# Attention phase: the weighting of gathered values split between VectorE and GpSimd, and the wait for reloading the local indices

A Trainium2 kernel in raw Bass, reviewed for correctness before it was run.

## The reference

~~~python
import numpy as np
import jax
import jax.numpy as jnp
def _softmax(x, axis=-1):
    return jax.nn.softmax(x, axis=axis)
def _gelu(x):
    return jax.nn.gelu(x, approximate=True)
def _silu(x):
    return jax.nn.silu(x)
def _sigmoid(x):
    return jax.nn.sigmoid(x)
def _layernorm(x, axis=-1, eps=1e-05):
    m = jnp.mean(x, axis=axis, keepdims=True)
    v = jnp.var(x, axis=axis, keepdims=True)
    return (x - m) / jnp.sqrt(v + eps)
def _scatter_add(tgt, idx, src, axis=0):
    return tgt.at[idx].add(src)
def _segment_sum(src, seg, n):
    return jax.ops.segment_sum(src, seg, n)
kernel_name = 'mk_gnn_ffn_d1_gnn_r8_d9da6f'
def setup_inputs(seed: int=0):
    np.random.seed(seed)
    _w = jnp.asarray
    def _rec_inputs():
        import jax
        import jax.numpy as jnp
        _gk = jax.random.key(seed)
        x = -0.0003713 + 1 * jax.random.normal(jax.random.fold_in(_gk, 1), (6250, 256), jnp.float32)
        src = jax.random.randint(jax.random.fold_in(_gk, 2), (200000,), 0, 6250, jnp.int32)
        dst = jnp.minimum((6250 * jax.random.uniform(jax.random.fold_in(_gk, 3), (200000,)) ** 2.0).astype(jnp.int32), 49999)
        _o = jnp.argsort(dst, stable=True)
        src = src[_o]
        dst = dst[_o]
        return (x, src, dst)
    x, src, dst = _rec_inputs()
    def _L0_gnn_setup():
        import jax, jax.numpy as jnp
        import numpy as np
        N = 6250
        M = 100000
        H = 8
        DK = 32
        DV = 32
        DE = 256
        INV_SQRT_DK = float(1.0 / np.sqrt(DK))
        key = jax.random.key(seed)
        k0, k1, k2, k3 = jax.random.split(key, 4)
        x = jax.random.normal(k0, (N, DE), dtype=jnp.float32)
        edge_index = jax.random.randint(k1, (2, M), 0, N, dtype=jnp.int64)
        qkv_out = (2 * DK + DV) * H
        W_qkv = jax.random.normal(k2, (qkv_out, DE), dtype=jnp.float32) / np.sqrt(DE).astype(np.float32)
        b_qkv = jnp.zeros((qkv_out,), dtype=jnp.float32)
        W_ff = jax.random.normal(k3, (DE, DV * H), dtype=jnp.float32) / np.sqrt(DV * H).astype(np.float32)
        b_ff = jnp.zeros((DE,), dtype=jnp.float32)
        return {'x': x, 'edge_index': edge_index, 'W_qkv': W_qkv, 'b_qkv': b_qkv, 'W_ff': W_ff, 'b_ff': b_ff}
    _L0_gnn_all = _L0_gnn_setup()
    _L0_gnn_in = {k: v for k, v in _L0_gnn_all.items() if k in ('W_qkv', 'b_qkv', 'W_ff', 'b_ff')}
    del _L0_gnn_all
    def _L0_ffn_setup():
        import jax, jax.numpy as jnp
        import numpy as np
        E = 8
        K = 2
        D = 256
        H = 512
        DOUT = 256
        EPS = 1e-05
        key = jax.random.key(seed)
        ks = jax.random.split(key, 9)
        s = 0.02
        return {'x': jax.random.normal(ks[0], (4, 1024, D), jnp.float32), 'gamma': 1.0 + 0.05 * jax.random.normal(ks[1], (D,), jnp.float32), 'beta': 0.05 * jax.random.normal(ks[2], (D,), jnp.float32), 'Wr': 0.01 * jax.random.normal(ks[3], (D, E), jnp.float32), 'br': jnp.zeros((E,), jnp.float32), 'W1': s * jax.random.normal(ks[4], (E, D, H), jnp.float32), 'b1': s * jax.random.normal(ks[5], (E, H), jnp.float32), 'W2': s * jax.random.normal(ks[6], (E, H, DOUT), jnp.float32), 'b2': s * jax.random.normal(ks[7], (E, DOUT), jnp.float32)}
    _L0_ffn_all = _L0_ffn_setup()
    _L0_ffn_in = {k: v for k, v in _L0_ffn_all.items() if k in ('gamma', 'beta', 'Wr', 'br', 'W1', 'b1', 'W2', 'b2')}
    del _L0_ffn_all
    return {'x': x, 'src': src, 'dst': dst, 'L0_gnn_W_qkv': _L0_gnn_in['W_qkv'], 'L0_gnn_b_qkv': _L0_gnn_in['b_qkv'], 'L0_gnn_W_ff': _L0_gnn_in['W_ff'], 'L0_gnn_b_ff': _L0_gnn_in['b_ff'], 'L0_ffn_gamma': _L0_ffn_in['gamma'], 'L0_ffn_beta': _L0_ffn_in['beta'], 'L0_ffn_Wr': _L0_ffn_in['Wr'], 'L0_ffn_br': _L0_ffn_in['br'], 'L0_ffn_W1': _L0_ffn_in['W1'], 'L0_ffn_b1': _L0_ffn_in['b1'], 'L0_ffn_W2': _L0_ffn_in['W2'], 'L0_ffn_b2': _L0_ffn_in['b2']}
def reference(x, src, dst, L0_gnn_W_qkv, L0_gnn_b_qkv, L0_gnn_W_ff, L0_gnn_b_ff, L0_ffn_gamma, L0_ffn_beta, L0_ffn_Wr, L0_ffn_br, L0_ffn_W1, L0_ffn_b1, L0_ffn_W2, L0_ffn_b2):
    import jax
    import jax.numpy as jnp
    def _L0_gnn_ref(x, edge_index, W_qkv, b_qkv, W_ff, b_ff):
        import jax, jax.numpy as jnp
        import numpy as np
        N = 6250
        M = 100000
        H = 8
        DK = 32
        DV = 32
        DE = 256
        INV_SQRT_DK = float(1.0 / np.sqrt(DK))
        senders, receivers = (edge_index[0], edge_index[1])
        qkv = x @ W_qkv.T + b_qkv
        Q = qkv[:, :DK * H].reshape(N, H, DK)
        K = qkv[:, DK * H:2 * DK * H].reshape(N, H, DK)
        V = qkv[:, 2 * DK * H:].reshape(N, H, DV)
        att = jnp.einsum('mhd,mhd->mh', Q[receivers], K[senders]) * INV_SQRT_DK
        seg_max = jax.ops.segment_max(att, receivers, num_segments=N)
        e = jnp.exp(att - jax.lax.stop_gradient(seg_max)[receivers])
        denom = jax.ops.segment_sum(e, receivers, num_segments=N)[receivers]
        attention = jnp.where(denom > 0, e / denom, jnp.zeros_like(e))
        out = jax.ops.segment_sum(attention[:, :, None] * V[senders], receivers, num_segments=N)
        return out.reshape(N, H * DV) @ W_ff.T + b_ff
    def _L0_ffn_ref(x, gamma, beta, Wr, br, W1, b1, W2, b2):
        import jax, jax.numpy as jnp
        import numpy as np
        E = 8
        K = 2
        D = 256
        H = 512
        DOUT = 256
        EPS = 1e-05
        mu = jnp.mean(x, axis=-1, keepdims=True)
        var = jnp.mean(jnp.square(x - mu), axis=-1, keepdims=True)
        xn = (x - mu) * jax.lax.rsqrt(var + EPS) * gamma + beta
        logits = jnp.einsum('bsd,de->bse', xn, Wr) + br
        top_vals, top_idx = jax.lax.top_k(logits, K)
        w = jax.nn.softmax(top_vals, axis=-1)
        w_full = jnp.einsum('bsk,bske->bse', w, jax.nn.one_hot(top_idx, E, dtype=w.dtype))
        y = jnp.zeros(x.shape[:-1] + (DOUT,), x.dtype)
        for e in range(E):
            h = jax.nn.gelu(jnp.einsum('bsd,dh->bsh', xn, W1[e]) + b1[e], approximate=False)
            y_e = jnp.einsum('bsh,hd->bsd', h, W2[e]) + b2[e]
            y = y + y_e * w_full[..., e, None]
        return y
    edge_index = jnp.stack([src, dst])
    x = x + _L0_gnn_ref(_layernorm(x, axis=-1), edge_index, L0_gnn_W_qkv, L0_gnn_b_qkv, L0_gnn_W_ff, L0_gnn_b_ff)
    x = x + _L0_ffn_ref(_layernorm(x, axis=-1)[None], L0_ffn_gamma, L0_ffn_beta, L0_ffn_Wr, L0_ffn_br, L0_ffn_W1, L0_ffn_b1, L0_ffn_W2, L0_ffn_b2)[0]
    return x
_drawn_inputs = setup_inputs
def setup_inputs(seed=0):
    import zlib
    import numpy as np
    out = dict(_drawn_inputs(seed))
    spreads = {'L0_gnn_b_qkv': (0.0, 0.1), 'L0_gnn_b_ff': (0.0, 0.1), 'L0_ffn_br': (0.0, 0.1)}
    factors = {'L0_ffn_gamma': 6.267, 'L0_ffn_beta': 5.122, 'L0_ffn_b1': 8.0, 'L0_ffn_b2': 4.454}
    for name, (base, spread) in spreads.items():
        noise = np.random.default_rng([zlib.crc32(name.encode()), seed]).standard_normal(out[name].shape)
        drawn = base * np.exp(spread * noise) if base else spread * noise
        out[name] = jnp.asarray(drawn.astype(out[name].dtype))
    for name, factor in factors.items():
        out[name] = (out[name] * factor).astype(out[name].dtype)
    return out
~~~

## The kernel before

This version passed the check below.

Parts that the change does not touch are left out, as marked.

~~~python
from contextlib import ExitStack
import concourse.bass as bass
from concourse import mybir
ALU = mybir.AluOpType
ACT = mybir.ActivationFunctionType
F32 = mybir.dt.float32
BF16 = mybir.dt.bfloat16
I32 = mybir.dt.int32
X = mybir.AxisListType.X
P = 128
NODES = 6250
EDGES = 200000
D = 256
HEADS = 8
DH = D // HEADS
KC = D // P
BLOCKS = -(-NODES // P)
ROWS = BLOCKS * P
TILES = -(-EDGES // P)
PAD_TILE = TILES
GV = 4
GROUPS = -(-((TILES + BLOCKS - 1 + BLOCKS * (GV - 1)) // GV) // 4) * 4
VISITS = GROUPS * GV
VC = -(-(VISITS + 8) // P)
VPAD = VC * P
BATCH = 16
BATCHES = VISITS // BATCH
STEPS = BATCH // 2
RING_STEPS = 2 * STEPS
LAG = STEPS + STEPS // 2
W = HEADS + D
HOLD = -(-VISITS // BATCH // 8) * 8
ROWTAB = 2 * HEADS * (BATCH + 1) + 2 * BATCH + 2
BIG = 1.0e30
SB = 7
ST = BLOCKS // SB
EXPERTS = 8
HID = 512
HC = HID // P
EPS = 1e-5
TOP = 2
PAIR = 2 * P
PAIRS = -(-(ROWS * TOP + EXPERTS * (PAIR - 1)) // PAIR)
PAIRS = PAIRS - 1 if ROWS * TOP + EXPERTS * (PAIR - 1) < PAIRS * PAIR else PAIRS
PLACES = 2 * PAIRS
NOWHERE = 1 << 20
SCALE = float(DH) ** -0.5
assert ST * SB == BLOCKS and VISITS % (2 * BATCH) == 0 and D == HEADS * DH
class Core:
# ... lines 50 to 52 left out
    def sem(self, name):
        return self.stack.enter_context(self.nc.semaphore(name))
# ... lines 55 to 67 left out
def tensors(nc, stack):
    def sb(name, shape, dt):
        return stack.enter_context(nc.sbuf_tensor(name, shape, dt))
    def ps(name, shape, dt):
        return stack.enter_context(nc.psum_tensor(name, shape, dt))
# ... lines 73 to 127 left out
def phase_project(nc, core, d):
    with ExitStack() as st:
# ... lines 130 to 145 left out
        with nc.Block() as block:
# ... lines 147 to 188 left out
            def _(act):
                def split_queries(t):
                    for part, src, source_done in ((0, None, "qkv"), (1, rest1, "r1"), (2, rest2, "r2")):
                        for j in range(SB):
                            n = t * SB + j
                            act.wait_ge(s[source_done], n + 1)
                            source = qkv[:, j, 0:D] if src is None else src[:, j, :]
                            wait_here(act, core)
                            act.copy(core.q_parts[:, bass.ds((n * 3 + part) * D, D)],
# ... lines 198 to 202 left out
                def second(t):
                    for j in range(SB):
                        act.wait_ge(s["tp"], t * SB + j + 1)
                        need(act, s["qkvp"], t * SB)
                        act.copy(xhT[:, j, :, :], tp[j % 2][:, :, 0:P]).then_inc(s["xhT"], 1)
                    if not isinstance(t, int) or t > 0:
                        split_queries(t - 1)
                rounds(act, first, second)
                split_queries(ST - 1)
            @block.gpsimd
            def _(pool):
                def second(t):
                    for part in range(2):
                        for j in range(SB):
# ... lines 217 to 220 left out
                            need(pool, s[("q2", "q3")[part]], t * SB)
                            src = rest1[:, j, :] if part else qkv[:, j, 0:D]
                            dst = rest2 if part else rest1
                            pool.tensor_tensor(dst[:, j, :], src, core.q_parts[:, bass.ds((n * 3 + part) * D, D)],
                                               ALU.subtract).then_inc(s[("r1", "r2")[part]], 1)
                rounds(pool, lambda t: None, second)
            @block.tensor
            def _(pe):
                def second(t):
                    for j in range(SB):
                        n = t * SB + j
                        pe.wait_ge(s["xh"], n + 1)
                        need(pe, s["xhT"], n if j == 0 else n - 1)
                        for k in range(KC):
                            mm = pe.transpose(tp[j % 2][:, k, 0:P], xh[:, j, k * P:(k + 1) * P], core.ident[:, :])
                        mm.then_inc(s["tp"], 1)
                    for j in range(SB):
                        n = t * SB + j
                        pe.wait_ge(s["xhT"], n + 1)
                        need(pe, s["qkv"], n if j == 0 else (n - 1 if j == 1 else n - 2))
                        for lo, hi in ((0, 512), (512, 768)):
                            for k in range(KC):
# ... lines 243 to 246 left out
def phase_route(nc, core, d):
# ... lines 248 to 250 left out
    with ExitStack() as st:
# ... lines 252 to 256 left out
        visit_i = sb("r_visit_i", [P, VC], I32)
        visit = sb("r_visit", [P, VC], F32)
        below = sb("r_below", [P, NB1, full + 1], F32)
        cnt = sb("r_cnt", [P, NB1], F32)
        T = sb("r_T", [P, NB1], F32)
# ... lines 262 to 299 left out
        with nc.Block() as block:
# ... lines 301 to 312 left out
            def _(sp):
                dst_first = d["edges"][:, P:P + 1]
                sp.wait_ge(padded, 1)
                sp.dma_start(first[:, 0:full].unsqueeze(2),
                             dst_first[0:full * P, :].rearrange("(p c) o -> p c o", c=full),
                             allow_slow_non_contiguous=True).then_inc(first_in, 16)
# ... lines 319 to 321 left out
                sp.wait_ge(ends_ready, 1)
                visits = d["ends_table"][1:VPAD + 1, :].rearrange("(c p) k -> p c k", p=P)
                sp.dma_start(visits, ends[:, :, :]).then_inc(ends_out, 16)
                sp.dma_start(d["ends_table"][0:1, :], before[:, :]).then_inc(ends_out, 16)
                sp.dma_start(d["block_table"].rearrange("(c p) -> p c", p=P).unsqueeze(2),
                             block_i[:, :].unsqueeze(2), allow_slow_non_contiguous=True).then_inc(ends_out, 16)
                sp.dma_start(d["begins_table"].rearrange("(c p) e -> p c e", p=P), begins[:, :, :]
                             ).then_inc(begins_out, 16)
# ... lines 330 to 332 left out
                sp.dma_start(prev[:, :, :], d["ends_table"][0:VISITS, :].rearrange("(b v) k -> b v k", v=BATCH)
                             ).then_inc(ends_in, 16)
                sp.dma_start(core.block_of[:, :].unsqueeze(2),
                             d["block_table"][0:VISITS].rearrange("(o g v) -> o g v", o=1, v=GV)[:, :, 0:1],
                             allow_slow_non_contiguous=True).then_inc(ends_in, 16)
# ... lines 338 to 363 left out
            def _(dve):
# ... lines 365 to 372 left out
                dve.tensor_copy(bound[:, :], bound_i[:, :])
                dve.tensor_copy(visit[:, :], visit_i[:, :])
                dve.memset(one[:, :], 1.0)
                then(dve.tensor_copy(firstf[:, :], first[:, :]))
                then(dve.tensor_tensor(below[:, :, :], firstf[:, :].unsqueeze(1).to_broadcast([P, NB1, full + 1]),
                                       bound[:, :].unsqueeze(2).to_broadcast([P, NB1, full + 1]), ALU.is_lt))
                dve.tensor_reduce(cnt[:, :], below[:, :, :], X, ALU.add).then_inc(step, 1)
                dve.wait_ge(cnt_ps, 1)
# ... lines 381 to 394 left out
                dve.tensor_tensor(steps[:, 2, 1:BLOCKS], T[:, 2:NB1], T[:, 1:BLOCKS], ALU.subtract)
                then(dve.tensor_tensor(ge[:, :, :], visit[:, :].unsqueeze(2).to_broadcast([P, VC, BLOCKS]),
                                       v0[:, :].unsqueeze(1).to_broadcast([P, VC, BLOCKS]), ALU.is_ge))
                for n, out in enumerate((vb, vt, vend)):
                    then(dve.tensor_tensor(tmp[:, :, :], ge[:, :, :],
                                           steps[:, n, :].unsqueeze(1).to_broadcast([P, VC, BLOCKS]), ALU.mult))
                    then(dve.tensor_reduce(out[:, :], tmp[:, :, :], X, ALU.add))
                then(dve.tensor_tensor(vt[:, :], vt[:, :], visit[:, :], ALU.add))
                then(dve.tensor_tensor(ok[:, :], vt[:, :], vend[:, :], ALU.is_le))
                then(dve.tensor_scalar(vt[:, :], vt[:, :], -float(PAD_TILE), None, ALU.add))
# ... lines 405 to 445 left out
                for way in range(2):
                    part = table[:, way * span:(way + 1) * span].rearrange("b (h v) -> b h v", h=HEADS)
                    edge = 0 if way == 0 else BATCH
                    dve.memset(part[:, :, edge:edge + 1], -BIG)
                    ins = dve.tensor_copy(part[:, :, 1 - way:BATCH + 1 - way],
                                          through[:, way, :].unsqueeze(1).to_broadcast([BATCHES, HEADS, BATCH]))
                ins.then_inc(table_ready, 1)
def batches(eng, body, total, after, before=2):
# ... lines 454 to 461 left out
    for B in range(before + 2 * loops, total + after):
        peeled(B)
def has(B, n, off):
    return B is None or 0 <= STEPS * B + n + off < STEPS * BATCHES
def phase_attention(nc, core, d):
    GROUP_STEPS = GV // 2
    SPAN = HEADS * (BATCH + 1)
    with ExitStack() as st:
        sb, ps = tensors(nc, st)
        kv_ring = sb("a_kv_ring", [P, 2 * RING_STEPS, 2 * D], F32)
        meta = sb("a_meta", [P, 2, 2 * BATCH], I32)
        begins = sb("a_begins", [P, 2, P + 1], F32)
        rows = sb("a_rows", [1, ROWTAB], F32)
        local = sb("a_local", [P, 2, BATCH], F32)
        onehot = sb("a_onehot", [P, 2, 2, P], BF16)
        onehotT = sb("a_onehotT", [P, 2, 2, P], BF16)
        onehot32 = sb("a_onehot32", [P, 2, 2, P], F32)
        prod = sb("a_prod", [P, 2, 2 * D], F32)
        att = sb("a_att", [P, 2, BATCH * HEADS], F32)
        scratch = sb("a_scratch", [P, 2 * SPAN], F32)
        fwd, diff = scratch[:, 0:P], scratch[:, P:2 * P]
        segmax = sb("a_segmax", [P, P], F32)
        ends = sb("a_ends", [1, 2, SPAN], F32)
        chain = scratch[0:1, :].rearrange("o (w k) -> o w k", w=2)
        carry = sb("a_carry", [1, 2, P], F32)
        drop = sb("a_drop", [1, 2, HEADS], F32)
        tp = [ps(f"a_tp{i}", [P, 8, P], BF16) for i in range(2)]
        q_edge = [ps(f"a_q_edge{i}", [P, 2 * D], F32) for i in range(2)]
        acc_ps = ps("a_acc", [P, 512], F32)
        turn = ps("a_turn", [P, 512], F32)
        small = ps("a_small", [P, 512], F32)
        p_ps = ps("a_p", [P, 512], F32)
        FIRST, CARRY, SCALES = 128, 256, 272
        row_in = [core.sem(f"a_row_in{i}") for i in range(RING_STEPS)]
        meta_in = [core.sem(f"a_meta_in{i}") for i in range(2)]
        begins_in = [core.sem(f"a_begins_in{i}") for i in range(2)]
        local_in = [core.sem(f"a_local_in{i}") for i in range(2)]
        rows_in = core.sem("a_rows_in")
        onehot_done, tp_done, onehotT_done, q_edge_done, prod_done, att_done, onehot32_done, pv_done, mm_done = (
            core.sem("a_" + n) for n in ("onehot", "tp", "onehotT", "q_edge", "prod", "att", "onehot32", "pv", "mm"))
        acc_done = core.sem("a_acc_done")
        turned, segmax_done, ends_done, carry_done, carried, diff_done, diff_turned, p_done, p_col_done = (
            core.sem("a_" + n) for n in ("turned", "segmax", "ends", "carry", "carried", "diff", "diff_turned", "p",
                                         "p_col"))
        own, scaled = core.sem("a_own"), core.sem("a_scaled")
        OWN = 6
        with nc.Block() as block:
            @block.sync
            def _(sp):
                def batch(at, rounds, c, B):
                    if has(B, 0, 0):
                        need(sp, prod_done, at(STEPS, -STEPS))
                        need(sp, onehot_done, at(STEPS, -STEPS))
                        sp.dma_start(meta[:, c, :], d["meta_table"][:, bass.ds(at(2 * BATCH), 2 * BATCH)]
                                     ).then_inc(meta_in[c], 16)
                    if has(B, 0, -STEPS):
                        need(sp, carry_done, at(1, -1))
                        sp.dma_start(rows[:, :], d["row_table"][bass.ds(at(1, -1), 1), :]).then_inc(rows_in, 16)
                    if has(B, 0, 0):
                        need(sp, diff_done, at(1, -1))
                        sp.dma_start(begins[:, c, :], d["begins_table"][bass.ds(at(BATCH), BATCH), :].unsqueeze(1)
                                     .to_broadcast([BATCH, HEADS, P + 1])).then_inc(begins_in[c], 16)
                    if has(B, 0, -STEPS):
                        need(sp, onehot32_done, at(STEPS, -2 * STEPS))
                        sp.dma_start(local[:, 1 - c, :], d["meta_table"][:, bass.ds(at(2 * BATCH, -BATCH), BATCH)]
                                     .bitcast(F32)).then_inc(local_in[1 - c], 16)
                batches(sp, batch, BATCHES, 2)
            @block.gpsimd
            def _(pool):
                last_row = pool.to_reg(ROWS - 1)
                def batch(at, rounds, c, B):
                    if not has(B, 0, 0):
                        return
                    need(pool, meta_in[c], 16 * (rounds + 1))
                    for n in range(STEPS):
                        slot = c * STEPS + n
                        need(pool, mm_done, at(STEPS, n - RING_STEPS + 1))
                        wait_here(pool, core)
                        for u in range(2):
                            pool.indirect_dma_start(
                                kv_ring[:, 2 * slot + u, :], None, d["kv_table"],
                                bass.IndirectOffsetOnAxis(ap=meta[:, c, 2 * n + u:2 * n + u + 1], axis=0),
                                bounds_check=last_row, oob_is_err=False).then_inc(row_in[slot], 16)
                batches(pool, batch, BATCHES, 2)
            @block.vector
            def _(dve):
                def product(at, rounds, c, n, B):
                    if not has(B, n, 0):
                        return
                    h, slot = n % 2, c * STEPS + n
                    need(dve, att_done, at(STEPS, n - 1))
                    need(dve, row_in[slot], 32 * (rounds + 1))
                    need(dve, q_edge_done, at(STEPS, n + 1))
                    dve.tensor_tensor(prod[:, h, :].rearrange("p (u k) -> p u k", u=2),
                                      q_edge[h][:, :].rearrange("p (u k) -> p u k", u=2),
                                      kv_ring[:, 2 * slot:2 * slot + 2, 0:D], ALU.mult).then_inc(prod_done, 1)
                def score(at, c, n, B):
                    if not has(B, n, -1):
                        return
                    m = (n - 1) % STEPS
                    cc = c if n else 1 - c
                    need(dve, prod_done, at(STEPS, n))
                    dve.tensor_reduce(att[:, cc, m * 2 * HEADS:(m + 1) * 2 * HEADS],
                                      prod[:, m % 2, :].rearrange("p (g k) -> p g k", k=DH), X,
                                      ALU.add).then_inc(att_done, 1)
                def in_visit_scans(pen, source, own_count):
                    dve.tensor_tensor_scan(fwd[:, :], pen[:, 0:P], source, -BIG, ALU.add, ALU.max).then_inc(own, 1)
                    dve.wait_ge(own, own_count)
                    return dve.tensor_tensor_scan(segmax[:, ::-1], pen[:, 1:P + 1][:, ::-1], fwd[:, ::-1], -BIG,
                                                  ALU.add, ALU.max)
                def maxima(at, rounds, c, n, B):
                    if n not in (1, 2, 3) or not has(B, 0, -STEPS):
                        return
                    rounds, c = (rounds if c else (rounds - 1)), 1 - c
                    pen, row = begins[:, c, :], rows
                    owned = lambda k: at(OWN, k - OWN)
                    if n == 1:
                        need(dve, turned, at(1))
                        need(dve, begins_in[c], 16 * (rounds + 1))
                        in_visit_scans(pen, turn[:, 0:P], owned(1)).then_inc(segmax_done, 1)
                    elif n == 2:
# ... lines 583 to 587 left out
                        dve.tensor_copy(back[:, :, 0:BATCH], small[0:1, FIRST:FIRST + P]
                                        .rearrange("o (v h) -> o h v", h=HEADS)).then_inc(own, 1)
                        dve.tensor_scalar(att[0:1, c, :], core.iota_bf[0:1, :], row[:, ROWTAB - 1:ROWTAB], None,
                                          ALU.is_equal)
                        dve.wait_ge(own, owned(2))
                        dve.tensor_tensor_scan(chain[:, 0, :], row[:, 0:SPAN], ends[:, 0, :], -BIG, ALU.add, ALU.max)
                        dve.tensor_tensor_scan(chain[:, 1, :][:, ::-1], row[:, SPAN:2 * SPAN][:, ::-1],
                                               ends[:, 1, :][:, ::-1], -BIG, ALU.add, ALU.max).then_inc(own, 1)
                        dve.wait_ge(own, owned(3))
                        by_head = chain[:, :, :].rearrange("o w (h v) -> o w v h", h=HEADS)
                        for way, first in ((0, 0), (1, 1)):
                            enter = row[:, 2 * SPAN + way * BATCH:2 * SPAN + (way + 1) * BATCH]
                            dve.tensor_tensor(carry[:, way, :].rearrange("o (v h) -> o v h", h=HEADS),
                                              by_head[:, way, first:first + BATCH, :],
                                              enter.unsqueeze(2).to_broadcast([1, BATCH, HEADS]), ALU.add)
                        dve.tensor_tensor(drop[:, 0, :], run[:, :, 0], by_head[:, 1, 0, :],
                                          ALU.subtract).then_inc(own, 1)
                        dve.wait_ge(own, owned(4))
                        dve.tensor_copy(run[:, :, 0], by_head[:, 0, BATCH, :])
                        dve.tensor_scalar(drop[:, 1, :], drop[:, 0, :], 0.0, row[:, ROWTAB - 2:ROWTAB - 1], ALU.min,
                                          ALU.mult).then_inc(carry_done, 1)
                    else:
                        need(dve, carried, at(1))
                        for way, e in ((0, 0), (1, P - 1)):
                            col = small[:, CARRY + way:CARRY + way + 1]
                            ins = dve.tensor_tensor(segmax[:, e:e + 1], col, segmax[:, e:e + 1], ALU.max)
                        ins.then_inc(own, 1)
                        dve.wait_ge(own, owned(5))
                        in_visit_scans(pen, segmax[:, :], owned(6)).then_inc(diff_scans, 1)
                        need(dve, diff_scans, at(1))
                        dve.tensor_tensor(diff[:, :], turn[:, 0:P], segmax[:, :], ALU.subtract).then_inc(diff_done, 1)
                diff_scans = core.sem("a_diff_scans")
                def load_block(at, n):
                    return dve.value_load(core.block_of[0:1, bass.ds(at(STEPS // 2, n // 2 - (LAG + 2) // 2), 1)],
                                          min_val=0, max_val=BLOCKS - 1)
                def add_group(at, n, B):
                    if n == 5 and has(B, n, -LAG):
                        blk = dve.value_load(core.block_of[0:1, bass.ds(at(STEPS // 2, -STEPS // 2), 1)],
                                             min_val=0, max_val=BLOCKS - 1)
                        need(dve, acc_done, at(STEPS // 2, -STEPS // 2))
                        need(dve, p_done, at(1))
                        wait_here(dve, core)
                        a = core.acc[:, bass.ds(blk * W, W)]
                        f = p_ps[:, P:P + HEADS]
                        sums, total = a[:, HEADS:W].rearrange("p (h k) -> p h k", h=HEADS), a[:, 0:HEADS]
                        dve.tensor_tensor(total, f, total, ALU.mult)
                        dve.tensor_tensor(sums, f.unsqueeze(2).to_broadcast([P, HEADS, DH]), sums,
                                          ALU.mult).then_inc(scaled, 1)
                    if n % 2 == 0 and has(B, n, -LAG - 1):
                        blk = load_block(at, n)
                        need(dve, mm_done, at(STEPS, n - LAG))
                        need(dve, acc_done, at(STEPS // 2, n // 2 - (LAG + 2) // 2))
                        need(dve, scaled, at(1) if n == 6 else at(1, -1))
                        wait_here(dve, core)
                        a = core.acc[:, bass.ds(blk * W, W)]
                        dve.tensor_tensor(a, acc_ps[:, 0:W], a, ALU.add).then_inc(acc_done, 1)
                def weigh(at, c, n, B):
                    if not has(B, n, -LAG):
                        return
                    slot = (c * STEPS + n - LAG) % RING_STEPS
                    m = slot % STEPS
                    need(dve, p_done, at(1) if n >= 4 else at(1, -1))
                    v = kv_ring[:, 2 * slot:2 * slot + 2, D:2 * D].rearrange("p u (g k) -> p u g k", k=DH)
                    p = p_ps[:, m * 2 * HEADS:(m + 1) * 2 * HEADS].rearrange("p (u g) -> p u g", u=2)
                    dve.tensor_tensor(v, p.unsqueeze(3).to_broadcast([P, 2, HEADS, DH]), v,
                                      ALU.mult).then_inc(pv_done, 1)
                def batch(at, rounds, c, B):
                    for n in range(STEPS):
                        maxima(at, rounds, c, n, B)
                        product(at, rounds, c, n, B)
                        score(at, c, n, B)
                        weigh(at, c, n, B)
                        add_group(at, n, B)
                dve.memset(ends[:, :, :], -BIG)
                batches(dve, batch, BATCHES, 2)
            @block.tensor
            def _(pe):
                def turn_one_hots(at, c, n, B, ahead):
                    if not has(B, n, ahead):
                        return
                    s = n + ahead
                    need(pe, onehot_done, at(STEPS, s + 1))
                    need(pe, onehotT_done, at(STEPS, s - 1))
                    for u in range(2):
                        mm = pe.transpose(tp[s % 2][:, u, :], onehot[:, s % 2, u, :], core.ident_bf[:, :])
                    mm.then_inc(tp_done, 1)
                def expand_queries(at, c, n, B, ahead):
                    if not has(B, n, ahead):
                        return
                    s = n + ahead
                    blk = pe.value_load(core.block_of[0:1, bass.ds(at(STEPS // 2, s // GROUP_STEPS), 1)],
                                        min_val=0, max_val=BLOCKS - 1)
                    need(pe, onehotT_done, at(STEPS, s + 1))
                    need(pe, prod_done, at(STEPS, s - 1))
                    for u in range(2):
                        for part in range(3):
                            mm = pe.matmul(q_edge[s % 2][:, u * D:(u + 1) * D], onehotT[:, s % 2, u, :],
                                           core.q_parts[:, bass.ds((blk * 3 + part) * D, D)],
                                           start=(part == 0), stop=(part == 2))
                    mm.then_inc(q_edge_done, 1)
                def sum_values(at, c, n, B):
                    if not has(B, n, -LAG - 1):
                        return
                    r = n - LAG - 1
                    slot = (c * STEPS + r) % RING_STEPS
                    need(pe, pv_done, at(STEPS, r + 1))
                    need(pe, onehot32_done, at(STEPS, r + 1))
                    need(pe, p_col_done, at(1) if n >= 5 else at(1, -1))
                    if r % 2 == 0:
                        need(pe, acc_done, at(STEPS // 2, r // 2))
                    for u in range(2):
                        mm = pe.matmul(acc_ps[:, 0:W], onehot32[:, r % 2, u, :],
                                       kv_ring[:, 2 * slot + u, D - HEADS:2 * D],
                                       start=(r % 2 == 0 and u == 0), stop=(r % 2 == 1 and u == 1))
                    mm.then_inc(mm_done, 1)
                def maxima(at, c, n, B):
                    if not has(B, 0, -STEPS):
                        return
                    if n == 0:
                        need(pe, att_done, at(STEPS))
                        need(pe, p_col_done, at(1, -1))
                        pe.transpose(turn[:, 0:P], att[:, 1 - c, :], core.ident[:, :]).then_inc(turned, 1)
                    elif n == 1:
                        need(pe, segmax_done, at(1))
                        pe.transpose(small[0:1, 0:P], segmax[:, P - 1:P], core.ident[:, :])
                        pe.transpose(small[0:1, FIRST:FIRST + P], segmax[:, 0:1], core.ident[:, :]
                                     ).then_inc(ends_done, 1)
                    elif n == 2:
                        need(pe, carry_done, at(1))
                        wait_here(pe, core)
                        for way in range(2):
                            pe.transpose(small[:, CARRY + way:CARRY + way + 1], carry[0:1, way, :],
                                         core.ident[0:1, 0:1])
                        pe.matmul(small[:, SCALES:SCALES + HEADS], att[0:1, 1 - c, :], drop[0:1, 1, :], start=True,
                                  stop=True).then_inc(carried, 1)
                    elif n == 3:
                        need(pe, diff_done, at(1))
                        pe.transpose(turn[:, 0:P], diff[:, :], core.ident[:, :]).then_inc(diff_turned, 1)
                def batch(at, rounds, c, B):
                    for n in range(STEPS):
                        sum_values(at, c, n, B)
                        expand_queries(at, c, n, B, 1)
                        maxima(at, c, n, B)
                        turn_one_hots(at, c, n, B, 2)
                start = lambda k, off=0: off
                for n in range(2):
                    turn_one_hots(start, 0, n, 0, 0)
                expand_queries(start, 0, 0, 0, 0)
                batches(pe, batch, BATCHES, 2)
            @block.scalar
            def _(act):
                apart, onehot_apart = core.sem("a_apart"), core.sem("a_onehot_apart")
                def copy_turned(at, n, B, ahead):
                    if not has(B, n, ahead):
                        return
                    s = n + ahead
                    need(act, tp_done, at(STEPS, s + 1))
                    need(act, q_edge_done, at(STEPS, s - 1))
                    act.copy(onehotT[:, s % 2, :, :], tp[s % 2][:, 0:2, :]).then_inc(onehotT_done, 1)
                def one_hots_apart(at, rounds, c, n, B, ahead):
                    if not has(B, n, ahead):
                        return
                    if n + ahead >= STEPS:
                        rounds, c = (rounds + 1 if c else rounds), 1 - c
                    need(act, meta_in[c], 16 * (rounds + 1))
                    need(act, tp_done, at(STEPS, n + ahead - 1))
                    m = (n + ahead) % STEPS
# ... lines 755 to 759 left out
                def one_hots(at, n, B, ahead):
                    if not has(B, n, ahead):
                        return
                    h = (n + ahead) % 2
                    need(act, onehot_apart, at(STEPS, n + ahead + 1))
                    act.activation(onehot[:, h, :, :], onehot[:, h, :, :], ACT.Relu, scale=-1.0,
                                   bias=core.ones[:, 0:1]).then_inc(onehot_done, 1)
                def wide_one_hots_apart(at, rounds, c, n, B):
                    if not has(B, n, -LAG):
                        return
                    r = n - LAG
                    slot = (c * STEPS + r) % RING_STEPS
                    c, m = slot // STEPS, slot % STEPS
                    need(act, mm_done, at(STEPS, r - 1))
                    need(act, local_in[c], 16 * (rounds if n >= 4 and c or n < 4 else rounds + 1))
                    for u in range(2):
                        ins = act.activation(onehot32[:, r % 2, u, :], core.iota_bf[:, :], ACT.Abs, scale=-1.0,
                                             bias=local[:, c, 2 * m + u:2 * m + u + 1])
                    ins.then_inc(apart, 1)
                def wide_one_hots(at, n, B):
                    if not has(B, n, -LAG):
                        return
                    r = n - LAG
                    need(act, apart, at(STEPS, r + 1))
                    act.activation(onehot32[:, r % 2, :, :], onehot32[:, r % 2, :, :], ACT.Relu, scale=-1.0,
                                   bias=core.ones[:, 0:1]).then_inc(onehot32_done, 1)
                def exponentials(at, c, n, B):
                    if n != 3 or not has(B, 0, -STEPS):
                        return
                    need(act, diff_turned, at(1))
                    need(act, pv_done, at(STEPS, -STEPS))
                    need(act, scaled, at(1, -1))
                    act.activation(p_ps[:, 0:P], turn[:, 0:P], ACT.Exp, scale=SCALE)
                    act.activation(p_ps[:, P:P + HEADS], small[:, SCALES:SCALES + HEADS], ACT.Exp, scale=SCALE
                                   ).then_inc(p_done, 1)
                    lo = (1 - c) * BATCH
                    act.activation(kv_ring[:, lo:lo + BATCH, D - HEADS:D],
                                   turn[:, 0:P].rearrange("p (v h) -> p v h", h=HEADS), ACT.Exp, scale=SCALE
                                   ).then_inc(p_col_done, 1)
                def batch(at, rounds, c, B):
                    for n in range(STEPS):
# ... lines 801 to 813 left out
def phase_node(nc, core, d):
    with ExitStack() as st:
# ... lines 816 to 839 left out
        def free_slot(eng, sem, n, j):
            need(eng, sem, n if j == 0 else n - 1)
        def y1_at(n):
            return core.acc[:, bass.ds(n * W + HEADS, D)]
        with nc.Block() as block:
            @block.sync
# ... lines 846 to 877 left out
            def _(pool):
                pool.wait_ge(par_in, 16 * (4 + 2 * KC))
                def first(t):
                    for j in range(SB):
# ... lines 882 to 884 left out
                        pool.tensor_tensor(
                            o[:, j, :].rearrange("p (h k) -> p h k", k=DH),
                            y1_at(n).rearrange("p (h k) -> p h k", k=DH),
                            inv_l[:, 1, j, :].unsqueeze(2).to_broadcast([P, HEADS, DH]), ALU.mult).then_inc(s["o"], 1)
                    for j in range(SB):
                        pool.wait_ge(x_in, 16 * (t + 1))
# ... lines 891 to 893 left out
            def _(dve):
# ... lines 895 to 908 left out
                def layernorm(t, r):
                    for j in range(SB):
                        n = t * SB + j
                        if r == 0:
                            dve.wait_ge(s["y1"], n + 1)
                        else:
                            dve.wait_ge(s["ln"], 2 * t * SB + j + 1)
                        wait_here(dve, core)
                        dve.bn_stats(stats[:, r, j, :], ln[:, 0, j, :] if r else y1_at(n)).then_inc(s["stats"], 1)
                    for j in range(SB):
                        dve.wait_ge(s["stats"], (2 * t + r) * SB + j + 1)
# ... lines 920 to 927 left out
                    for j in range(SB):
                        wait_here(dve, core)
                        dve.tensor_scalar(ln[:, r, j, :], ln[:, 0, j, :] if r else y1_at(t * SB + j),
                                          mv[:, r, j, 0:1], rstd[:, r, j:j + 1], ALU.subtract,
                                          ALU.mult).then_inc(s["ln"], 1)
                def logits(t):
                    dve.wait_ge(s["lp"], (t + 1) * SB)
                    dve.tensor_tensor(core.logits[:, bass.ds(t * SB, SB), :],
                                      lp[:, 0:SB * EXPERTS].rearrange("p (j e) -> p j e", e=EXPERTS),
                                      br[:, :].unsqueeze(1).to_broadcast([P, SB, EXPERTS]), ALU.add
                                      ).then_inc(s["logits"], 1)
                def later(t, more=True):
# ... lines 940 to 1024 left out
def phase_gate(nc, core, d):
    NE, COLS = BLOCKS * EXPERTS, SB * TOP
    with ExitStack() as st:
# ... lines 1028 to 1067 left out
        def over_experts(a):
            return a.unsqueeze(2).to_broadcast([P, BLOCKS, EXPERTS])
        def in_rounds(eng, body):
            body(0)
# ... lines 1072 to 1393 left out
def dram_tables(nc, d):
    for name, shape, dt in (("kv_table", (ROWS, 2 * D), F32), ("z_table", (ROWS, D), F32),
# ... lines 1396 to 1398 left out
        d[name] = nc.dram_tensor(name, shape, dt).ap()
_WEIGHTS = {"W_qkv": "L0_gnn_W_qkv", "b_qkv": "L0_gnn_b_qkv", "W_ff": "L0_gnn_W_ff", "b_ff": "L0_gnn_b_ff",
            "gamma": "L0_ffn_gamma", "beta": "L0_ffn_beta", "Wr": "L0_ffn_Wr", "br": "L0_ffn_br",
            "W1": "L0_ffn_W1", "b1": "L0_ffn_b1", "W2": "L0_ffn_W2", "b2": "L0_ffn_b2"}
def kernel(**inputs):
# ... lines 1404 to 1417 left out
    d = {name: nc.dram_tensor("in_" + name, a.shape, mybir.dt.from_np(a.dtype), kind="ExternalInput").ap()
         for name, a in arrays.items()}
    dram_tables(nc, d)
    d["out"] = nc.dram_tensor("out", (ROWS, D), F32, kind="ExternalOutput").ap()
# ... lines 1422 to 1425 left out
~~~

## The change

VectorE multiplies every gathered value row by its exponential, which loads the busiest engine of the attention loop. The change gives the second visit of each odd step to GpSimd. That engine reads the weights from the eight columns of `kv_ring` which ScalarE already fills for the denominator matmul, because it cannot read PSUM. A new semaphore `pv_odd_done` tells TensorE when GpSimd's share is ready, and the SP reload of `local` now waits for one more wide one-hot.

~~~diff
--- before.py
+++ after.py
@@ -502,9 +502,9 @@
         acc_done = core.sem("a_acc_done")
         turned, segmax_done, ends_done, carry_done, carried, diff_done, diff_turned, p_done, p_col_done = (
             core.sem("a_" + n) for n in ("turned", "segmax", "ends", "carry", "carried", "diff", "diff_turned", "p",
                                          "p_col"))
-        own, scaled = core.sem("a_own"), core.sem("a_scaled")
+        own, scaled, pv_odd_done = core.sem("a_own"), core.sem("a_scaled"), core.sem("a_pv_odd")
         OWN = 6
         with nc.Block() as block:
             @block.sync
             def _(sp):
@@ -521,20 +521,31 @@
                         need(sp, diff_done, at(1, -1))
                         sp.dma_start(begins[:, c, :], d["begins_table"][bass.ds(at(BATCH), BATCH), :].unsqueeze(1)
                                      .to_broadcast([BATCH, HEADS, P + 1])).then_inc(begins_in[c], 16)
                     if has(B, 0, -STEPS):
-                        need(sp, onehot32_done, at(STEPS, -2 * STEPS))
+                        need(sp, onehot32_done, at(STEPS, 1 - 2 * STEPS))
                         sp.dma_start(local[:, 1 - c, :], d["meta_table"][:, bass.ds(at(2 * BATCH, -BATCH), BATCH)]
                                      .bitcast(F32)).then_inc(local_in[1 - c], 16)
                 batches(sp, batch, BATCHES, 2)
             @block.gpsimd
             def _(pool):
                 last_row = pool.to_reg(ROWS - 1)
+                def weigh(at, c, n, B):
+                    r = n - LAG - 2
+                    if r % 2 == 0 or not has(B, n, -LAG - 2):
+                        return
+                    need(pool, p_col_done, at(1, r // STEPS + 1))
+                    visit = 2 * ((c * STEPS + r) % RING_STEPS) + 1
+                    v = kv_ring[:, visit, D:2 * D].rearrange("p (g k) -> p g k", k=DH)
+                    p = kv_ring[:, visit, D - HEADS:D].unsqueeze(2).to_broadcast([P, HEADS, DH])
+                    pool.tensor_tensor(v, v, p, ALU.mult).then_inc(pv_odd_done, 1)
                 def batch(at, rounds, c, B):
-                    if not has(B, 0, 0):
-                        return
-                    need(pool, meta_in[c], 16 * (rounds + 1))
+                    if has(B, 0, 0):
+                        need(pool, meta_in[c], 16 * (rounds + 1))
                     for n in range(STEPS):
+                        weigh(at, c, n, B)
+                        if not has(B, 0, 0):
+                            continue
                         slot = c * STEPS + n
                         need(pool, mm_done, at(STEPS, n - RING_STEPS + 1))
                         wait_here(pool, core)
                         for u in range(2):
@@ -648,10 +659,11 @@
                     m = slot % STEPS
                     need(dve, p_done, at(1) if n >= 4 else at(1, -1))
                     v = kv_ring[:, 2 * slot:2 * slot + 2, D:2 * D].rearrange("p u (g k) -> p u g k", k=DH)
                     p = p_ps[:, m * 2 * HEADS:(m + 1) * 2 * HEADS].rearrange("p (u g) -> p u g", u=2)
-                    dve.tensor_tensor(v, p.unsqueeze(3).to_broadcast([P, 2, HEADS, DH]), v,
-                                      ALU.mult).then_inc(pv_done, 1)
+                    visits = 2 if m % 2 == 0 else 1
+                    dve.tensor_tensor(v[:, 0:visits], p[:, 0:visits].unsqueeze(3).to_broadcast([P, visits, HEADS, DH]),
+                                      v[:, 0:visits], ALU.mult).then_inc(pv_done, 1)
                 def batch(at, rounds, c, B):
                     for n in range(STEPS):
                         maxima(at, rounds, c, n, B)
                         product(at, rounds, c, n, B)
@@ -690,8 +702,10 @@
                         return
                     r = n - LAG - 1
                     slot = (c * STEPS + r) % RING_STEPS
                     need(pe, pv_done, at(STEPS, r + 1))
+                    if r % 2 == 1:
+                        need(pe, pv_odd_done, at(STEPS // 2, r // 2 + 1))
                     need(pe, onehot32_done, at(STEPS, r + 1))
                     need(pe, p_col_done, at(1) if n >= 5 else at(1, -1))
                     if r % 2 == 0:
                         need(pe, acc_done, at(STEPS // 2, r // 2))
~~~

## The check

The check is the build for the chip, then a run in the instruction-level simulator with its race detector on. The run must end, and the outputs must be finite and agree with the reference within bounds. The ways it can end:

A. it passes
B. a data race: two accesses to the same memory (SBUF, PSUM or DRAM) that nothing orders, a PSUM bank conflict among them
C. a semaphore race: a wait that different increments can meet, or an increment or clear that is not ordered with a wait and can change what the wait sees
D. deadlock or hang: instructions wait on each other for ever, whether the build finds the cycle, the simulator stops, or the run times out
E. NaN or inf turns up in an output or on the way
F. wrong values: finite, but they differ from the reference by more than the check allows
G. a read of memory that was never written or still holds another tile's data, or an access out of bounds
H. the build refuses the kernel: no space, an operand or instruction that the hardware rules do not allow, or a check of the builder such as low-precision accumulation
I. the chip stops the program with an error

## The review, before the run

Notation: B is the batch, n the step in it, s the global step. STEPS = 8, LAG = 12, the ring has 16 slots, and BATCHES = 110.

**Split of work.** VectorE uses `visits = 2 if m % 2 == 0 else 1`, and m has the parity of s. GpSimd skips even r and takes `visit = 2 * (...) + 1`, which is u = 1. Each visit is weighted exactly once, and the two engines write disjoint rows.

**Weights.** ScalarE writes exp(turn) to `p_ps` and, with the same scale and `(v h)` order, to `kv_ring[:, lo:lo + BATCH, D - HEADS:D]`. GpSimd therefore multiplies by the same fp32 values. No operand is in PSUM, and a broadcast GpSimd `tensor_tensor` is already used in `phase_node`.

**`p_col_done` count.** r = n-14. For n = 1, 3, 5, r // 8 is -2, so the wait is for B-1, meaning batches up to B-2. For n = 7, r is -7 and the wait is for B. ScalarE makes increment B at (B, 3) for batch B-1. Both values are right.

**`pv_odd_done` count.** TensorE waits for 4B + r//2 + 1 with s = 8B + r. Step s is odd step number s//2 + 1, so the count is exact. Even steps need no such wait.

**Ends of the loop.** The first share is s = 1 at B = 1, n = 7. The last, s = 8·BATCHES - 1, falls at B = BATCHES + 1, n = 5, inside the two trailing batches. The old early return is now a `continue` after `weigh`, so those batches still run. At B = 2 the rolled loop starts at s = 3.

**Gather before GpSimd's in-place write.** GpSimd does not wait on `row_in`. The order comes through a chain: VectorE's product waits on `row_in`, then `prod_done`, `att_done`, `turned`, `segmax_done`, the carry steps, `diff_done`, `diff_turned` and `p_col_done`. Every link is a semaphore wait.

**Slot reuse.** The gather for s+16 waits for `mm_done` ≥ s+1. That matmul waited for `pv_odd_done`, so GpSimd's read of the weights and its write of the values are both finished. ScalarE's next write of these columns comes after that gather.

**`p_ps`.** Its rewrite waits on `pv_done`, still one increment per step from VectorE, its only reader for the weights. GpSimd never reads this bank.

**Deadlock.** This deserves the least trust, because TensorE at step t = s+13 waits for GpSimd at t+1.
- Before weighing s, GpSimd has issued gathers up to step s+13. The last needs the matmul of s-3, which TensorE has already issued.
- s is odd, so t+1 has odd n and lies in the same batch. `meta_in` for that batch needs only `prod_done` and `onehot_done` ≥ 8B-8.
- The tightest case is s = 8b+1, at GpSimd (b+1, 7), which holds the gather of 8b+15 until batch b's exponentials. These come from the engines' step (b+1, 3), where products reach only 8b+11. There is no cycle.
- VectorE's `add_group` at (B, 6) needs the matmul of 8B-7, hence GpSimd (B, 7) and `p_col_done` ≥ B, already due at (B, 3).

**`local` reload.** The buffer's last reader is step 8B-17, so the old threshold 8B-16 was enough. The new 8B-15 is stricter and safe. It waits for ScalarE at (B-1, 4), which needs the matmul of 8B-18 and the `local` data issued in SP batch B-1. SP issues meta, rows and begins of batch B earlier, so nothing circles back. At B = 1 the count is -7, a non-positive argument such as `need` already receives elsewhere.

**Build.** One more semaphore is allocated. The odd-step matmul has four waits, as the even-step one already had. The sliced APs keep matching shapes: [P, visits, 8, 32] on VectorE and [P, 8, 32] on GpSimd.

**Numerics.** The same fp32 product is computed on another engine.

The residual doubt is in helpers not shown, such as `need`, `batches` and the semaphore total.

A 0.83, B 0.05, C 0.03, D 0.04, E 0.005, F 0.015, G 0.005, H 0.02, I 0.005.

Forecast: A

## The result

The version passed the check.

## Which parts matter

Each of these was run through the same check:

- the change without its part at lines 532 to 537 (from `def batch(at, rounds, c, B):`) of the kernel before: deadlocked ("DeadlockException: Deadlock detected! / simulate(): machine quiescent with 5 timeline(s) still parked — deadlock: /   core 0 I-1932: parked on SemWait { wait: SyncWait { sync_type: semaphore, id: 167, ant_name: Some("a_prod"), wait_mode: sem_ge_reg, wait_value: None, wait_reg: Some("SP_tmp_1929") }, receive_overhead_ns: 0 }")
- the change without its part at lines 652 to 653 (from `dve.tensor_tensor(v, p.unsqueeze(3).to_broadcast([P, 2, HEADS, DH]), v`) of the kernel before: failed with a data race ("RaceCondition: Single-core race (core 0) / READ(a_kv_ring) without proper synchronization with prior op WRITE(a_kv_ring) which is DVE instruction #336, but this READ is only synchronized with DVE instructions through #328. / Prior Instruction I-2388 : DVE TensorTensor wait:S[a_p]>=1 out=[dt.float32@a_kv_ring_set+1280:[[16384, 128], [512, 2], [1, 256]]] in=[dt.float32@a_p_set+16:[[512, 128], [1, 16], [0, 32]], dt.float32@a_kv_ring_set+1280:[[16384, 128], [512, 2], [1, 256]]] op=AluOpType.mult  update:S[a_pv]++1")

## Why

**Splitting the rows.** VectorE now takes `visits = 2 if m % 2 == 0 else 1`. GpSimd skips even `r` and takes `2 * ((c * STEPS + r) % RING_STEPS) + 1`. On an odd step VectorE owns the first row and GpSimd the second.

The run without VectorE's part shows what that buys. The reported VectorE write starts at element 1280 of `kv_ring` and covers two rows. With 512 elements per row this is 2·512 + 256, the value half of rows 2 and 3, so slot 1. Its wait `S[a_p]>=1` and its `p_ps` offset 16 (m = 1) place it at batch 1, n = 5, which is step 1.

GpSimd's share of step 1 reads row 3. In `weigh` it waits only on `p_col_done`, which leads back to VectorE's `diff_done`. Counting from that subtract at batch 1, n = 3, VectorE issues product, score, product, score, weigh, product, score, weigh. That is eight instructions, and the report says #336 against "only synchronized with DVE instructions through #328". The report does not name the reader; the code leaves GpSimd. In the shipped version VectorE's weighting of step 1 leaves row 3 alone; its product reads the key half of that row earlier, on the ordered chain.

**The new semaphore.** TensorE waits `at(STEPS // 2, r // 2 + 1)`. For step 1 it runs at batch 1, n = 6 with r = -7, so the wait is 4 - 4 + 1 = 1, the first GpSimd increment.

In the run without GpSimd's loop change, `weigh` is never called and nothing increments `pv_odd_done`. In code order, TensorE's step runs `sum_values` before `expand_queries`. It stops at batch 1, n = 6 with queries expanded only through step 14. VectorE's step runs `product` before `add_group`, so it can reach 15 products. It then stops in `add_group` at n = 6, which needs `mm_done` of 2. SP, the engine in the report, is parked on `a_prod`; its batch 3 would need 16.

The same part replaces the early `return` with `continue`. The last odd steps fall in the trailing batches, up to batch BATCHES + 1, n = 5. Calling `weigh` after the old return would leave TensorE waiting there (not run).

**Weights before use.** `need(pool, p_col_done, at(1, r // STEPS + 1))` asks for B - 1 at n = 1, 3, 5 and for B at n = 7, which matches the batch that owns the step. One less would, at n = 7 for example, let GpSimd read the columns before ScalarE writes them (not run). The same chain runs back through scores and products to `row_in`, so the gathered row has landed too.

**Slot reuse.** The gather into a slot waits `at(STEPS, n - RING_STEPS + 1)` on `mm_done`, the matmul of the slot's last step. For odd steps that matmul waited on `pv_odd_done`. Dropping that wait would leave the matmul unordered with GpSimd's write, and the gather, which GpSimd issues later in its own program, with no printed semaphore wait behind that write (not run).

**No cycle.** GpSimd is in order, so a blocked `weigh` holds later gathers. The tightest case is step 8b + 1 at (b+1, 7). By then gathers through 8b + 14 are issued, and batch b's exponentials need products only through about 8b + 11. The full run ended.

**Not settled.** The stricter `local` wait, 8B - 15 against 8B - 16, was not run alone. By the code the old value already covers the buffer's last reader, step 8B - 17, so nothing shows it was needed. The helpers `need` and `batches` are not fully printed.

## On a chip

The pass says nothing about speed: GpSimd now does multiplies as well as the gathers' descriptors, and the Trainium skill's page "GPSIMD Engine Reference" puts two-input elementwise work there at about twice VectorE's time. That page also says the eight Q7 cores are not ordered by program order; the new multiply stays within its own partitions, and its readers wait on `pv_odd_done`, so the code raises no such hazard. No chip run is shown.

## The review in hindsight

The forecast was right. The deciding step was following one odd row from gather to reuse: `row_in`, the product and score chain, `p_col_done`, GpSimd's write, `pv_odd_done`, the matmul, `mm_done`, the next gather. By the code, both runs with a part left out broke at step 1, an odd step.

The deadlocked run bears on the wait behind "Step s is odd step number s//2 + 1, so the count is exact": with no GpSimd increment the wait is never met, though that run does not test the exact number. "Each visit is weighted exactly once, and the two engines write disjoint rows" is what the racing run depends on. The review also worked out the tight in-order case on GpSimd with numbers.

On the `local` reload it showed only that the new wait is safe and that the old one was enough; the kernel before passed with the old wait, and no run pairs the old wait with the rest of the change.

## What to carry to other kernels

When part of one engine's in-place work moves to another, check at least three things together: the old engine's access shrinks to exclude the moved rows, the consumer waits on a new count for them, and the new engine makes every increment, including in trailing trips. The runs here show that leaving the old write wide gives a data race, and that leaving out the new engine's calls stops the kernel. The reported parked engine may be far from the missing increment, so count back along the waits.
